# A change to a kernel

A Trainium2 kernel in Tile. Each change is traced through the code before it is run; then its result is given, and at the end why.

## The inputs

From the reference program:

~~~python
kernel_name = 'mk_conv_attn_hybrid_d2_conv_nchw256_2a61af'
~~~

The reference program's inputs, by name, type and shape:

~~~text
x: float32 [8, 256, 32, 32]
L0_conv_norm1_w: float32 [256]
L0_conv_norm1_b: float32 [256]
L0_conv_norm2_w: float32 [256]
L0_conv_norm2_b: float32 [256]
L0_conv_gamma1: float32 [256, 1, 1]
L0_conv_gamma2: float32 [256, 1, 1]
L0_conv_qkv_w: float32 [512, 256]
L0_conv_qkv_g: float32 [512]
L0_conv_qkv_b: float32 [512]
L0_conv_qkv_m: float32 [512]
L0_conv_qkv_v: float32 [512]
L0_conv_pe_w: float32 [256, 1, 3, 3]
L0_conv_pe_g: float32 [256]
L0_conv_pe_b: float32 [256]
L0_conv_pe_m: float32 [256]
L0_conv_pe_v: float32 [256]
L0_conv_proj_w: float32 [256, 256]
L0_conv_proj_g: float32 [256]
L0_conv_proj_b: float32 [256]
L0_conv_proj_m: float32 [256]
L0_conv_proj_v: float32 [256]
L0_conv_pi_w: float32 [1024, 256]
L0_conv_dw_w: float32 [1024, 1, 3, 3]
L0_conv_fft_p: float32 [256, 1, 1, 8, 5]
L0_conv_po_w: float32 [256, 512]
L1_attn_WQ: float32 [256, 256]
L1_attn_WK: float32 [256, 256]
L1_attn_WV: float32 [256, 256]
L1_ffn_Wr: float32 [256, 8]
L1_ffn_br: float32 [8]
L1_ffn_W1: float32 [8, 256, 256]
L1_ffn_b1: float32 [8, 256]
L1_ffn_g1: float32 [8, 256]
L1_ffn_be1: float32 [8, 256]
L1_ffn_m1: float32 [8, 256]
L1_ffn_v1: float32 [8, 256]
L1_ffn_W2: float32 [8, 256, 256]
L1_ffn_b2: float32 [8, 256]
L1_ffn_g2: float32 [8, 256]
L1_ffn_be2: float32 [8, 256]
L1_ffn_m2: float32 [8, 256]
L1_ffn_v2: float32 [8, 256]
L1_ffn_Wo: float32 [8, 256, 256]
L1_ffn_bo: float32 [8, 256]
~~~

## The kernel

This version passes the check below. Parts that the changes do not touch are left out, as marked.

~~~python
import math
from contextlib import ExitStack
import concourse.bass as bass
import concourse.tile as tile
from concourse import mybir
from concourse.masks import make_identity
from concourse._compat import with_exitstack
F32 = mybir.dt.float32
F32R = mybir.dt.float32r
BF16 = mybir.dt.bfloat16
AF = mybir.ActivationFunctionType
ALU = mybir.AluOpType
AX = mybir.AxisListType
PSUM = bass.MemoryType.PSUM
DRAM = bass.MemoryType.DRAM
P = 128
B, C, H, W = 8, 256, 32, 32
N = H * W
HALF = 512
KC = C // P
NH, KD, HD = 4, 32, 64
HID = 2 * C
NE = 8
PS = 8
NT = N // P
QC = 256
BAND = PS * W
BN_EPS = 1e-5
RMS_EPS = 1e-6
LN_EPS = 1e-5
A_EPS = 1e-9
MOE_EPS = 1e-3
_VEC = [
    ("n1w", 2), ("n1b", 2), ("n2w", 2), ("n2b", 2), ("gam1", 2), ("gam2", 2),
    ("qkv_g", 4), ("qkv_b", 4), ("qkv_m", 4), ("qkv_v", 4),
    ("pe_g", 2), ("pe_b", 2), ("pe_m", 2), ("pe_v", 2),
    ("proj_g", 2), ("proj_b", 2), ("proj_m", 2), ("proj_v", 2),
    ("pe_w", 18), ("dw_w", 72),
    ("b1", 16), ("g1", 16), ("be1", 16), ("m1", 16), ("v1", 16),
    ("b2", 16), ("g2", 16), ("be2", 16), ("m2", 16), ("v2", 16),
    ("bo", 16),
]
_VOFF = {}
_n = 0
for _name, _w in _VEC:
# ... lines 46 to 51 stand in the diff
    tc: tile.TileContext,
    x: bass.AP,
    vecs: bass.AP,
    qkv_wT: bass.AP,
    proj_wT: bass.AP,
    pi_wT: bass.AP,
    po_wT: bass.AP,
    fft_pT: bass.AP,
    wqT: bass.AP,
    wkT: bass.AP,
    wvT: bass.AP,
    wr: bass.AP,
    br: bass.AP,
    w1: bass.AP,
    w2: bass.AP,
    wo: bass.AP,
    c_dft: bass.AP,
    c_idft: bass.AP,
    c_sel: bass.AP,
    out: bass.AP,
):
    nc = tc.nc
    xv = x.rearrange("b (k p) h w -> b p k (h w)", p=P)
    ov = out.rearrange("b (k p) h w -> b p k (h w)", p=P)
    const = ctx.enter_context(tc.tile_pool(name="const", bufs=1))
    dram = ctx.enter_context(tc.tile_pool(name="dram", bufs=1, space=DRAM))
    small = ctx.enter_context(tc.tile_pool(name="small", bufs=4))
    vec = const.tile([P, NVEC], F32, name="vec")
    nc.sync.dma_start(vec, vecs)
    def col(name, i=0, n=1):
        o, w = _VOFF[name]
        assert i + n <= w
        return vec[:, o + i : o + i + n]
    def cols(name):
        return col(name, 0, _VOFF[name][1])
    ident = const.tile([P, P], F32, name="ident")
    make_identity(nc, ident)
    mean_c = const.tile([P, P], F32, name="mean_c")
    nc.gpsimd.memset(mean_c, 1.0 / C)
    def const_col(val, name):
        c = const.tile([P, 1], F32, tag=name, name=name)
        nc.gpsimd.memset(c, val)
        return c
    eps_bn = const_col(BN_EPS, "eps_bn")
    eps_rms = const_col(RMS_EPS, "eps_rms")
    eps_ln = const_col(LN_EPS, "eps_ln")
    eps_moe = const_col(MOE_EPS, "eps_moe")
    def bn_fold(g, b, m, v, eps, name, extra=None):
        n = _VOFF[g][1]
        s = const.tile([P, n], F32, tag=f"{name}_s", name=f"{name}_s")
        o = const.tile([P, n], F32, tag=f"{name}_o", name=f"{name}_o")
        nc.scalar.activation(s, cols(v), AF.Sqrt, bias=eps)
        nc.vector.reciprocal(s, s)
        nc.vector.tensor_mul(s, s, cols(g))
        if extra is None:
            nc.vector.tensor_mul(o, cols(m), s)
            nc.vector.tensor_sub(o, cols(b), o)
        else:
            nc.vector.tensor_sub(o, cols(extra), cols(m))
            nc.vector.tensor_mul(o, o, s)
            nc.vector.tensor_add(o, o, cols(b))
        return s, o
    def transpose_rows(p, width, pT, q0, ps_t):
        nj = width // P
        for j0 in range(0, nj, 4):
            jn = min(4, nj - j0)
            tp = ps_t.tile([P, 4, P], F32, tag="tp", name="tp")
# ... lines 119 to 124 stand in the diff
        wpool = l0.enter_context(tc.tile_pool(name="w0", bufs=1))
        one = l0.enter_context(tc.tile_pool(name="one0", bufs=1))
        two = l0.enter_context(tc.tile_pool(name="two0", bufs=2))
        ps_s = l0.enter_context(tc.tile_pool(name="ps_s0", bufs=2, space=PSUM))
        ps_o = l0.enter_context(tc.tile_pool(name="ps_o0", bufs=1, space=PSUM))
        ps_m = l0.enter_context(tc.tile_pool(name="ps_m0", bufs=2, space=PSUM))
        def load_x(b):
            t[b] = two.tile([P, KC, N], F32, tag="t", name="t", bufs=3)
            nc.sync.dma_start(t[b], xv[b])
        load_x(0)
        qkvw = wpool.tile([P, KC, 2 * C], F32, name="qkvw")
        nc.sync.dma_start(qkvw, qkv_wT.rearrange("(k p) o -> p k o", p=P))
        projw = wpool.tile([P, KC, C], F32, name="projw")
        nc.sync.dma_start(projw, proj_wT.rearrange("(k p) o -> p k o", p=P))
        piw = wpool.tile([P, KC, 2 * HID], F32, name="piw")
        nc.sync.dma_start(piw, pi_wT.rearrange("(k p) o -> p k o", p=P))
        pow_ = wpool.tile([P, HID // P, C], F32, name="pow_")
        nc.sync.dma_start(pow_, po_wT.rearrange("(k p) o -> p k o", p=P))
        dft = wpool.tile([P, P], F32, name="dft")
        nc.sync.dma_start(dft, c_dft)
        idft = wpool.tile([P, P], F32, name="idft")
        nc.sync.dma_start(idft, c_idft)
        load_x(1)
        nf = PS * (PS // 2 + 1)
        filt = wpool.tile([P, 2, C], F32, name="filt")
        with tc.tile_pool(name="fset", bufs=1) as fset:
            sel = fset.tile([nf, P], F32, name="sel")
            nc.sync.dma_start(sel, c_sel)
            fp = fset.tile([nf, C], F32, name="fp")
            nc.sync.dma_start(fp, fft_pT)
            fps = ps_m.tile([P, HALF], F32, tag="mm", name="fps")
# ... lines 156 to 168 stand in the diff
        nc.gpsimd.memset(pick, 0.0)
        nc.gpsimd.affine_select(
            out=pick, in_=pick, compare_op=ALU.not_equal, fill=1.0, base=0,
            pattern=[[-1, NH], [0, P]], channel_multiplier=1,
        )
        nc.gpsimd.tensor_copy(pick_m, pick)
        pickr = one.tile([P, NH, HD], F32, tag="full", name="pickr")
        nc.gpsimd.memset(pickr, 0.0)
        for half in range(2):
            nc.gpsimd.affine_select(
                out=pickr, in_=pickr, compare_op=ALU.not_equal, fill=1.0, base=-(4 + 4 * half),
# ... lines 180 to 190 stand in the diff
            return p
        vpad = [padded(f"vpad{i}") for i in range(KC)]
        hpad = [padded(f"hpad{i}") for i in range(2)]
# ... lines 194 to 404 stand in the diff
        nc.sync.dma_start(t[b], t_d[b])
    zpool = ctx.enter_context(tc.tile_pool(name="z", bufs=1))
    wm = ctx.enter_context(tc.tile_pool(name="wm", bufs=1))
    z = [zpool.tile([P, KC, N], F32, tag=f"z{b}", name=f"z{b}") for b in range(B)]
    wrs = wm.tile([P, KC, NE], F32, name="wrs")
    nc.sync.dma_start(wrs, wr.rearrange("(k p) e -> p k e", p=P))
    brs = wm.tile([1, NE], F32, name="brs")
    nc.sync.dma_start(brs, br)
    ones1 = wm.tile([1, P], F32, name="ones1")
    nc.gpsimd.memset(ones1, 1.0)
    wT = wm.tile([NE, N], F32, name="wT")
    def layer_norm(b, work, ps_m):
        for h in range(2):
            hs = slice(h * HALF, (h + 1) * HALF)
            mu = ps_m.tile([P, HALF], F32, tag="mm", name="mu")
            for k in range(KC):
                nc.tensor.matmul(mu, mean_c, t[b][:, k, hs], start=(k == 0), stop=(k == KC - 1))
            sq = work.tile([P, KC, HALF], F32, tag="sq", name="sq")
            for k in range(KC):
                nc.vector.tensor_sub(z[b][:, k, hs], t[b][:, k, hs], mu)
                nc.gpsimd.tensor_mul(sq[:, k, :], z[b][:, k, hs], z[b][:, k, hs])
            var = ps_m.tile([P, HALF], F32, tag="mm", name="var")
            for k in range(KC):
                nc.tensor.matmul(var, mean_c, sq[:, k, :], start=(k == 0), stop=(k == KC - 1))
            r = work.tile([P, HALF], F32, tag="r", name="r")
            nc.scalar.activation(r, var, AF.Sqrt, bias=eps_ln)
            nc.vector.reciprocal(r, r)
            for k in range(KC):
                nc.vector.tensor_mul(z[b][:, k, hs], z[b][:, k, hs], r)
    with ExitStack() as l1:
        wpool = l1.enter_context(tc.tile_pool(name="w1", bufs=1))
        one = l1.enter_context(tc.tile_pool(name="one1", bufs=1))
        two = l1.enter_context(tc.tile_pool(name="two1", bufs=2))
        ps_s = l1.enter_context(tc.tile_pool(name="ps_s1", bufs=2, space=PSUM))
        ps_t = l1.enter_context(tc.tile_pool(name="ps_t1", bufs=2, space=PSUM))
        ps_m = l1.enter_context(tc.tile_pool(name="ps_m1", bufs=2, space=PSUM))
        ws = []
        for nm_, src in (("wq", wqT), ("wk", wkT), ("wv", wvT)):
            w_ = wpool.tile([P, KC, C], F32, tag=nm_, name=nm_)
            nc.sync.dma_start(w_, src.rearrange("(k p) o -> p k o", p=P))
            ws.append(w_)
        wq_s, wk_s, wv_s = ws
        feat = wpool.tile([P, KC, N], F32, name="feat")
        def causal_attention(b):
            layer_norm(b, one, ps_m)
            q = one.tile([P, KC, N], F32, tag="q", name="q")
            kk = one.tile([P, KC, N], F32, tag="k", name="kk")
            for g in range(KC):
                for h in range(2):
                    hs = slice(h * HALF, (h + 1) * HALF)
                    for w_, dst, sc in ((wq_s, q, 1.0 / math.sqrt(C)), (wk_s, kk, 1.0)):
                        pq = ps_m.tile([P, HALF], F32, tag="mm", name="pq1")
                        for k in range(KC):
                            nc.tensor.matmul(
                                pq, w_[:, k, g * P : (g + 1) * P], z[b][:, k, hs], start=(k == 0), stop=(k == KC - 1)
                            )
                        nc.scalar.activation(dst[:, g, hs], pq, AF.Copy, scale=sc)
            v = one.tile([P, NT, C], F32, tag="v", name="v")
            for j in range(0, NT, 2):
                pv = ps_m.tile([P, 2, C], F32, tag="mm", name="pv")
                for i in range(2):
                    js = slice((j + i) * P, (j + i + 1) * P)
                    for k in range(KC):
                        nc.tensor.matmul(pv[:, i, :], z[b][:, k, js], wv_s[:, k, :], start=(k == 0), stop=(k == KC - 1))
                nc.vector.tensor_copy(v[:, j : j + 2, :], pv)
            for qc in range(N // QC):
                nq = QC // P
                pT = one.tile([P, NT, QC], F32, tag="pT", name="pT1")
                for qt in range(nq):
                    i = qc * nq + qt
                    q0 = i * P
                    width = q0 + P
                    s = ps_s.tile([P, N], F32, tag="s", name="s1")
                    for h in range(2):
                        hs = slice(h * HALF, (h + 1) * HALF)
                        for k in range(KC):
                            nc.tensor.matmul(
                                s[:, hs], q[:, k, q0 : q0 + P], kk[:, k, hs], start=(k == 0), stop=(k == KC - 1)
                            )
                    nm = small.tile([P, 1], F32, tag="nm", name="nm1")
                    nc.vector.tensor_reduce(nm, s, AX.X, ALU.max, negate=True)
                    pr = two.tile([P, N], F32, tag="pr", name="pr1")
                    nc.scalar.activation(pr[:, :width], s[:, :width], AF.Exp, bias=nm)
# ... lines 488 to 496 left out
                    sm = small.tile([P, 1], F32, tag="sm", name="sm1")
                    nc.vector.scalar_tensor_tensor(
                        pr[:, :width], s[:, :width], 0.0, pr[:, :width], ALU.not_equal, ALU.mult, accum_out=sm
                    )
                    rs = small.tile([P, 1], F32, tag="rs", name="rs1")
                    nc.vector.tensor_scalar_add(rs, sm, A_EPS)
                    nc.vector.reciprocal(rs, rs)
                    nc.gpsimd.tensor_scalar(pr[:, :width], pr[:, :width], rs, 1.0, ALU.mult, ALU.mult)
                    transpose_rows(pr, width, pT, qt * P, ps_t)
                po = ps_m.tile([P, KC, QC], F32, tag="mm", name="po1")
                nj = (qc + 1) * nq
                for g in range(KC):
                    for j in range(nj):
                        c0 = max(0, j * P - qc * QC)
                        nc.tensor.matmul(
                            po[:, g, c0:], v[:, j, g * P : (g + 1) * P], pT[:, j, c0:], start=(j == 0), stop=(j == nj - 1)
                        )
                tb = t[b][:, :, qc * QC : (qc + 1) * QC]
                nc.vector.tensor_add(tb, tb, po)
        for b in range(B):
            causal_attention(b)
            layer_norm(b, one, ps_m)
# ... lines 519 to 522 left out
        nc.vector.tensor_scalar_mul(feat, feat, 1.0 / B)
        pwT = ps_s.tile([NE, N], F32, tag="s", name="pwT")
        for i in range(NT):
            lg = ps_m.tile([P, NE], F32, tag="mm", name="lg")
# ... lines 527 to 529 left out
            nm = small.tile([P, 1], F32, tag="nm", name="nmg")
            nc.vector.tensor_reduce(nm, lg, AX.X, ALU.max, negate=True)
            ge = small.tile([P, NE], F32, tag="ge", name="ge")
            sm = small.tile([P, 1], F32, tag="sm", name="smg")
            nc.scalar.activation(ge, lg, AF.Exp, bias=nm, accum_out=sm)
            rs = small.tile([P, 1], F32, tag="rs", name="rsg")
            nc.vector.reciprocal(rs, sm)
            nc.vector.tensor_scalar_mul(ge, ge, rs)
            nc.tensor.transpose(pwT[:, i * P : (i + 1) * P], ge, ident)
        nc.vector.tensor_copy(wT, pwT)
    with ExitStack() as l2:
        wp = l2.enter_context(tc.tile_pool(name="we", bufs=2))
        hp = l2.enter_context(tc.tile_pool(name="hp", bufs=2))
        ps = l2.enter_context(tc.tile_pool(name="ps2", bufs=8, space=PSUM))
        s1, o1 = bn_fold("g1", "be1", "m1", "v1", eps_moe, "bn1", extra="b1")
        s2, o2 = bn_fold("g2", "be2", "m2", "v2", eps_moe, "bn2", extra="b2")
        sel8 = hp.tile([NE, NE, P], F32, name="sel8", bufs=1)
# ... lines 547 to 556 left out
        for e in range(NE):
            w1s = wp.tile([P, KC, C], F32, tag="w1s", name="w1s")
            nc.sync.dma_start(w1s, w1[e].rearrange("(k p) o -> p k o", p=P))
            w2s = wp.tile([P, KC, C], F32, tag="w2s", name="w2s")
            nc.sync.dma_start(w2s, w2[e].rearrange("(k p) o -> p k o", p=P))
            wos = wp.tile([P, KC, C], F32, tag="wos", name="wos")
            nc.sync.dma_start(wos, wo[e].rearrange("(k p) o -> p k o", p=P))
            wb = wp.tile([P, N], F32, tag="wb", name="wb")
            for h in range(2):
                hs = slice(h * HALF, (h + 1) * HALF)
                pw = ps.tile([P, HALF], F32, tag="mm", name="pw")
                nc.tensor.matmul(pw, sel8[:, e, :], wT[:, hs], start=True, stop=True)
                nc.scalar.copy(wb[:, hs], pw)
            for b in range(B):
                for h in range(2):
                    hs = slice(h * HALF, (h + 1) * HALF)
                    def layer(dst, w_, src, sc, bi):
                        for g in range(KC):
                            pm = ps.tile([P, HALF], F32, tag="mm", name="pm")
                            for k in range(KC):
                                nc.tensor.matmul(
                                    pm, w_[:, k, g * P : (g + 1) * P], src[:, k, :], start=(k == 0), stop=(k == KC - 1)
                                )
                            c = KC * e + g
                            nc.scalar.activation(
                                dst[:, g, :], pm, AF.Relu, bias=bi[:, c : c + 1], scale=sc[:, c : c + 1]
                            )
                    h1 = hp.tile([P, KC, HALF], F32, tag="h1", name="h1")
                    layer(h1, w1s, z[b][:, :, hs], s1, o1)
                    h2 = hp.tile([P, KC, HALF], F32, tag="h2", name="h2")
                    layer(h2, w2s, h1, s2, o2)
                    for g in range(KC):
                        py = ps.tile([P, HALF], F32, tag="mm", name="pye")
                        for k in range(KC):
                            nc.tensor.matmul(
                                py, wos[:, k, g * P : (g + 1) * P], h2[:, k, :], start=(k == 0), stop=(k == KC - 1)
                            )
                        y = hp.tile([P, HALF], F32, tag="y", name="y", bufs=3)
                        nc.vector.scalar_tensor_tensor(
                            y, py, col("bo", KC * e + g), wb[:, hs], ALU.add, ALU.mult
                        )
                        nc.gpsimd.tensor_add(t[b][:, g, hs], t[b][:, g, hs], y)
# ... lines 599 to 604 left out
def _dft_constants(np):
    ps, nv = PS, PS // 2 + 1
    yy, xx = np.meshgrid(np.arange(ps), np.arange(ps), indexing="ij")
    basis, sel = [], []
    for v in range(nv):
        for u in range(ps):
            edge = v in (0, ps // 2)
            if edge and u > ps // 2:
                continue
            alone = edge and u in (0, ps // 2)
            row = np.zeros((ps, nv))
            row[u, v] += 0.5 if edge else 1.0
            if edge:
                row[(-u) % ps, v] += 0.5
            phase = 2.0 * np.pi * (u * yy + v * xx) / ps
            norm = np.sqrt((1.0 if alone else 2.0) / (ps * ps))
            basis.append(norm * np.cos(phase))
            sel.append(row)
            if not alone:
                basis.append(norm * np.sin(phase))
                sel.append(row)
    n = ps * ps
    basis, sel = np.stack(basis), np.stack(sel).reshape(n, ps * nv)
    dft = np.zeros((ps, 2, ps, 2, n))
    for k in range(2):
        dft[:, k, :, k, :] = basis.transpose(1, 2, 0)
    dft = dft.reshape(2 * n, 2 * n)
    sel = np.concatenate([sel, sel]).T
    return [np.ascontiguousarray(a, dtype=np.float32) for a in (dft, dft.T, sel)]
def kernel(**inputs):
# ... lines 635 to 637 left out
    from concourse import mybir as _mybir
    from concourse.bass_utils import run_bass_kernel_spmd as _run
    i = {k: _np.asarray(v) for k, v in inputs.items()}
    l0, l1 = "L0_conv_", "L1_ffn_"
    perm = _np.arange(C + 2 * NH * KD).reshape(NH, 2 * KD + HD)
    perm = _np.concatenate(
        [perm[:, :KD].reshape(-1), perm[:, KD : 2 * KD].reshape(-1), perm[:, 2 * KD :].reshape(-1)]
# ... lines 645 to 649 left out
    v = {
        "n1w": groups(i[l0 + "norm1_w"]), "n1b": groups(i[l0 + "norm1_b"]),
        "n2w": groups(i[l0 + "norm2_w"]), "n2b": groups(i[l0 + "norm2_b"]),
        "gam1": groups(i[l0 + "gamma1"]), "gam2": groups(i[l0 + "gamma2"]),
        "pe_w": taps(i[l0 + "pe_w"]), "dw_w": taps(i[l0 + "dw_w"]), "bo": groups(i[l1 + "bo"]),
# ... lines 655 to 662 left out
    dft, idft, sel = _dft_constants(_np)
    given = {
        "x": i["x"],
        "vecs": _np.concatenate([v[name] for name, _ in _VEC], axis=1),
# ... lines 667 to 670 left out
        "fft_pT": i[l0 + "fft_p"].reshape(C, -1).T,
# ... lines 672 to 679 left out
        "c_dft": dft,
        "c_idft": idft,
# ... lines 682 to 684 left out
    arrays, args = {}, []
    for name in _ARRAYS:
        a = _np.ascontiguousarray(given[name])
        arrays[f"in_{name}_dram"] = a
        args.append(nc.dram_tensor(f"in_{name}_dram", a.shape, _mybir.dt.from_np(a.dtype), kind="ExternalInput").ap())
    args.append(nc.dram_tensor("out_0_dram", (B, C, H, W), F32, kind="ExternalOutput").ap())
    with _tile.TileContext(nc) as tc:
        conv_attn_hybrid_kernel(tc, *args)
    r = _run(nc, [arrays], core_ids=[0])
    return r.results[0]["out_0_dram"]
~~~

## The check

Each version is built for the chip and then run in the instruction-level simulator with its race detector on. The run must end, and the outputs must be finite and agree with the reference within bounds. A version can fail by a data race, a semaphore race, a deadlock, NaN or inf, wrong values, a read of memory that it has not written, or a refusal by the build. The simulator fills memory that was never written with NaN and refuses most reads of bytes that still belong to an earlier tile. Tile gives a tile its slot at its first write; tiles of one tag take their slots in the order in which the code first writes them, while other ready work may be reordered; a deadlock over slots is found when the kernel is built.

## Change 1, to the kernel above

~~~diff
--- before.py
+++ after.py
@@ -46,6 +46,14 @@
     _VOFF[_name] = (_n, _w)
     _n += _w
 NVEC = _n
+class InOrder:
+    def __init__(self, tc, engine):
+        self._tc, self._engine = tc, engine
+    def __getattr__(self, name):
+        method = getattr(self._engine, name)
+        def call(*args, **kwargs):
+            return self._tc.keep_in_program_order(method(*args, **kwargs))
+        return call
 @with_exitstack
 def conv_attn_hybrid_kernel(
     ctx: ExitStack,
@@ -119,6 +127,7 @@
             for j in range(jn):
                 nc.tensor.transpose(tp[:, j, :], p[:, (j0 + j) * P : (j0 + j + 1) * P], ident)
             nc.scalar.copy(pT[:, j0 : j0 + jn, q0 : q0 + P], tp[:, :jn, :])
+    pe, act, dve, pool = (InOrder(tc, e) for e in (nc.tensor, nc.scalar, nc.vector, nc.gpsimd))
     t_d = [dram.tile([P, KC, N], F32, tag=f"td{b}", name=f"td{b}") for b in range(B)]
     t = [None] * B
     with ExitStack() as l0:
@@ -156,13 +165,34 @@
             nc.tensor.matmul(fps[:, :C], sel, fp, start=True, stop=True)
             nc.vector.tensor_copy(filt[:, 0, :], fps[:, :C])
             nc.vector.tensor_copy(filt[:, 1, :], fps[:, :C])
+        def through(w, bname, n, name):
+            ps = ps_m.tile([P, HALF], F32, tag="mm", name="thr")
+            for g in range(n):
+                for k in range(KC):
+                    nc.tensor.matmul(
+                        ps[:, g : g + 1], w[:, k, g * P : (g + 1) * P], col(bname, k), start=(k == 0), stop=(k == KC - 1)
+                    )
+            r = const.tile([P, n], F32, tag=name, name=name)
+            nc.vector.tensor_copy(r, ps[:, :n])
+            return r
         qkv_s, qkv_o = bn_fold("qkv_g", "qkv_b", "qkv_m", "qkv_v", eps_bn, "qkv")
+        qkv_n = through(qkvw, "n1b", 4, "qkv_n")
+        nc.vector.tensor_mul(qkv_n, qkv_n, qkv_s)
+        nc.vector.tensor_add(qkv_o, qkv_o, qkv_n)
         nc.vector.tensor_scalar_mul(qkv_s[:, 0:1], qkv_s[:, 0:1], KD ** -0.5)
         nc.vector.tensor_scalar_mul(qkv_o[:, 0:1], qkv_o[:, 0:1], KD ** -0.5)
         pe_s, pe_o = bn_fold("pe_g", "pe_b", "pe_m", "pe_v", eps_bn, "pe")
+        pe_w = const.tile([P, KC, 9], F32, name="pe_w")
+        for g in range(KC):
+            nc.vector.tensor_scalar_mul(pe_w[:, g, :], col("pe_w", 9 * g, 9), pe_s[:, g : g + 1])
         proj_s, proj_o = bn_fold("proj_g", "proj_b", "proj_m", "proj_v", eps_bn, "proj")
         nc.vector.tensor_mul(proj_s, proj_s, cols("gam1"))
         nc.vector.tensor_mul(proj_o, proj_o, cols("gam1"))
+        ng = HID // P
+        pi_o = through(piw, "n2b", 2 * ng, "pi_o")
+        dw_w = cols("dw_w").rearrange("p (g k) -> p g k", k=9)
+        dw_o = const.tile([P, 2 * ng], F32, name="dw_o")
+        nc.vector.tensor_mul(dw_o, pi_o, dw_w[:, :, 4])
         pick_m = wpool.tile([P, NH, P], F32R, name="pick_m")
         pick_r = wpool.tile([P, NH // 2, P], F32R, name="pick_r")
         pick = one.tile([P, NH, P], F32, tag="full", name="pick")
@@ -180,11 +210,8 @@
                 pattern=[[-1, NH], [0, HD]], channel_multiplier=1,
             )
         nc.gpsimd.tensor_copy(pick_r.rearrange("p a (b c) -> p (a b) c", c=HD), pickr)
-        stat = []
-        for i in range(2):
-            st = wpool.tile([P, N], F32R, name=f"stat{i}")
-            nc.gpsimd.memset(st.bitcast(F32), 0.0)
-            stat.append(st)
+        stat = wpool.tile([P, N], F32R, name="stat")
+        nc.gpsimd.memset(stat.bitcast(F32), 0.0)
         def padded(name):
             p = one.tile([P, H + 2, W + 2], F32, tag=name, name=name)
             nc.gpsimd.memset(p, 0.0)
@@ -194,211 +221,320 @@
         def interior(p, h):
             r = H // 2
             return p[:, 1 + h * r : 1 + (h + 1) * r, 1 : 1 + W]
-        def dwconv(dst, p, wname, g):
-            d3 = dst.rearrange("p (h w) -> p h w", w=W)
-            for k in range(9):
-                src = p[:, k // 3 : k // 3 + H, k % 3 : k % 3 + W]
-                wk = col(wname, 9 * g + k)
-                if k == 0:
-                    nc.vector.tensor_scalar_mul(d3, src, wk)
-                else:
-                    nc.vector.scalar_tensor_tensor(d3, src, wk, d3, ALU.mult, ALU.add)
-        def rms_norm(b, wname, bname):
-            xn = one.tile([P, KC, N], F32, tag="xn", name="xn")
+        def rows(ap):
+            return ap.rearrange("p (h w) -> p h w", w=W)
+        def tap(dst, p, w, k):
+            src = p[:, k // 3 : k // 3 + H, k % 3 : k % 3 + W]
+            dve.scalar_tensor_tensor(rows(dst), src, w[:, k : k + 1], rows(dst), ALU.mult, ALU.add)
+        OTHERS = (0, 1, 2, 3, 5, 6, 7, 8)
+        def rms_norm(b, wname, xn):
             for h in range(2):
                 hs = slice(h * HALF, (h + 1) * HALF)
-                sq = two.tile([P, KC, HALF], F32, tag="sq", name="sq", bufs=1)
-                for k in range(KC):
-                    nc.gpsimd.tensor_mul(sq[:, k, :], t[b][:, k, hs], t[b][:, k, hs])
+                sq = one.tile([P, KC, HALF], F32, tag="full", name="sq")
+                act.activation(sq, t[b][:, :, hs], AF.Square)
                 ms = ps_m.tile([P, HALF], F32, tag="mm", name="ms")
                 for k in range(KC):
-                    nc.tensor.matmul(ms, mean_c, sq[:, k, :], start=(k == 0), stop=(k == KC - 1))
-                r = two.tile([P, HALF], F32, tag="r", name="r", bufs=1)
-                nc.scalar.activation(r, ms, AF.Sqrt, bias=eps_rms)
-                nc.vector.reciprocal(r, r)
+                    pe.matmul(ms, mean_c, sq[:, k, :], start=(k == 0), stop=(k == KC - 1))
+                r = two.tile([P, HALF], F32, tag="rs", name="r")
+                act.activation(r, ms, AF.Sqrt, bias=eps_rms)
+                yield 2.0
+                dve.reciprocal(r, r)
                 for k in range(KC):
-                    nc.vector.tensor_mul(xn[:, k, hs], t[b][:, k, hs], r)
-                    nc.scalar.activation(
-                        xn[:, k, hs], xn[:, k, hs], AF.Identity, bias=col(bname, k), scale=col(wname, k)
-                    )
-            return xn
+                    dve.scalar_tensor_tensor(xn[:, k, hs], t[b][:, k, hs], col(wname, k), r, ALU.mult, ALU.mult)
+                yield 3.0
         def conv1x1(ps, w, o0, src, hs):
             for k in range(KC):
-                nc.tensor.matmul(
+                pe.matmul(
                     ps, w[:, k, o0 : o0 + P], src[:, k, hs], start=(k == 0), stop=(k == KC - 1)
                 )
-        def attention(b):
-            xn = rms_norm(b, "n1w", "n1b")
-            qst = one.tile([P, NH, N], F32R, tag="qst", name="qst")
-            kst = one.tile([P, NH, N], F32R, tag="kst", name="kst")
-            o = one.tile([P, KC, N], F32, tag="o", name="o")
-            for g in range(4):
-                full = one.tile([P, N], F32, tag="full", name="full") if g < 2 else o[:, g - 2, :]
-                for h in range(2):
-                    hs = slice(h * HALF, (h + 1) * HALF)
-                    pq = ps_m.tile([P, HALF], F32, tag="mm", name="pq")
-                    conv1x1(pq, qkvw, g * P, xn, hs)
-                    dst = full[:, hs]
-                    nc.scalar.activation(
-                        dst, pq, AF.Identity, bias=qkv_o[:, g : g + 1], scale=qkv_s[:, g : g + 1]
-                    )
-                    if g >= 2:
-                        nc.gpsimd.tensor_copy(interior(vpad[g - 2], h), dst.rearrange("p (h w) -> p h w", w=W))
-                if g < 2:
-                    hi = one.tile([P, N], F32R, tag="hi", name="hi")
-                    nc.gpsimd.tensor_copy(hi, full)
-                    lo = one.tile([P, N], F32R, tag="lo", name="lo")
-                    nc.gpsimd.tensor_sub(lo, full, hi.bitcast(F32))
-                    for r in range(4):
-                        src, dst = ((hi, lo, hi, lo)[r], qst) if g == 0 else ((hi, hi, lo, lo)[r], kst)
-                        for hd in range(NH):
-                            nc.sync.dma_start(
-                                dst[r * KD : (r + 1) * KD, hd, :].bitcast(F32), src[hd * KD : (hd + 1) * KD, :].bitcast(F32)
-                            )
-            vT = one.tile([P, NT, C], F32, tag="vT", name="vT")
+        att = {}
+        hid_of = {}
+        xn2 = {}
+        def qkv_group(b, g, dst):
+            for h in range(2):
+                hs = slice(h * HALF, (h + 1) * HALF)
+                pq = ps_m.tile([P, HALF], F32, tag="mm", name="pq")
+                conv1x1(pq, qkvw, g * P, att[b]["xn"], hs)
+                act.activation(dst[:, hs], pq, AF.Identity, bias=qkv_o[:, g : g + 1], scale=qkv_s[:, g : g + 1])
+                yield 1.7
+        def queries_keys(b):
+            att[b] = {"xn": one.tile([P, KC, N], F32, tag="xn", name="xn")}
+            yield from rms_norm(b, "n1w", att[b]["xn"])
+            for g in range(2):
+                full = one.tile([P, N], F32, tag="full", name="full")
+                yield from qkv_group(b, g, full)
+                hi = one.tile([P, N], F32R, tag=f"hi{g}", name="hi")
+                pool.tensor_copy(hi, full)
+                lo = one.tile([P, N], F32R, tag=f"lo{g}", name="lo")
+                pool.tensor_sub(lo, full, hi.bitcast(F32))
+                att[b][g] = (hi, lo)
+        def stack(b):
+            for g in range(2):
+                hi, lo = att[b][g]
+                name = ("qst", "kst")[g]
+                att[b][name] = st = one.tile([P, NH, N], F32R, tag=name, name=name)
+                for r in range(4):
+                    src = (hi, lo, hi, lo)[r] if g == 0 else (hi, hi, lo, lo)[r]
+                    for hd in range(NH):
+                        nc.sync.dma_start(
+                            st[r * KD : (r + 1) * KD, hd, :].bitcast(F32), src[hd * KD : (hd + 1) * KD, :].bitcast(F32)
+                        )
+        def values(b):
+            vT = att[b]["vT"] = one.tile([P, NT, C], F32, tag="vT", name="vT")
             for g in range(KC):
+                full = one.tile([P, N], F32, tag="full", name="vfull")
+                yield from qkv_group(b, 2 + g, full)
+                pool.tensor_copy(vpad[g][:, 1 : 1 + H, 1 : 1 + W], rows(full))
                 for j0 in range(0, NT, 4):
                     tp = ps_m.tile([P, 4, P], F32, tag="mm", name="tpv")
                     for j in range(4):
-                        nc.tensor.transpose(tp[:, j, :], o[:, g, (j0 + j) * P : (j0 + j + 1) * P], ident)
-                    nc.vector.tensor_copy(vT[:, j0 : j0 + 4, g * P : (g + 1) * P], tp)
+                        pe.transpose(tp[:, j, :], full[:, (j0 + j) * P : (j0 + j + 1) * P], ident)
+                    act.copy(vT[:, j0 : j0 + 4, g * P : (g + 1) * P], tp)
+                    yield 0.5
+        def v_conv(b):
+            o = att[b]["o"] = one.tile([P, KC, N], F32, tag="o", name="o")
             for g in range(KC):
-                dwconv(o[:, g, :], vpad[g], "pe_w", g)
-                nc.scalar.activation(
-                    o[:, g, :], o[:, g, :], AF.Identity, bias=pe_o[:, g : g + 1], scale=pe_s[:, g : g + 1]
-                )
-            yield
-            st = stat[b % 2]
+                mid = vpad[g][:, 1 : 1 + H, 1 : 1 + W]
+                act.activation(rows(o[:, g, :]), mid, AF.Identity, bias=pe_o[:, g : g + 1], scale=pe_w[:, g, 4:5])
+            for g in range(KC):
+                for k in OTHERS:
+                    tap(o[:, g, :], vpad[g], pe_w[:, g, :], k)
+                    yield 1.3
+        def maxima(b):
+            qst, kst = att[b]["qst"], att[b]["kst"]
             nq = HALF // P
-            for half in range(2):
-                tq = ps_m.tile([P, 4, P], F32, tag="mm", name="tq")
-                for i in range(nq):
-                    qt = half * nq + i
-                    qs = slice(qt * P, (qt + 1) * P)
-                    sg = small.tile([P, 3, NH], F32, tag="sg", name="sg")
-                    sm = small.tile([P, NH], F32, tag="sm", name="sm")
-                    for hd in range(NH):
-                        s = ps_s.tile([P, N], F32, tag="s", name="sa")
-                        for h in range(2):
-                            hs = slice(h * HALF, (h + 1) * HALF)
-                            nc.tensor.matmul(s[:, hs], qst[:, hd, qs], kst[:, hd, hs], start=True, stop=True)
-                        nm = sg[:, 0, hd : hd + 1]
-                        nc.vector.tensor_reduce(nm.bitcast(F32R), s, AX.X, ALU.max, negate=True)
-                        junk = two.tile([P, N], BF16, tag="junk", name="junk")
-                        nc.scalar.activation(junk, s, AF.Exp, bias=nm, accum_out=sm[:, hd : hd + 1])
-                    nc.vector.reciprocal(sm, sm)
-                    nc.vector.tensor_copy(sg[:, 1, :].bitcast(F32R), sm)
-                    nc.vector.tensor_sub(sg[:, 2, :].bitcast(F32R), sm, sg[:, 1, :])
-                    nc.tensor.transpose(tq[: 3 * NH, i, :], sg.rearrange("p a b -> p (a b)"), ident)
-                    yield
-                nc.vector.tensor_copy(
-                    st[: 3 * NH, half * HALF : (half + 1) * HALF].rearrange("p (a b) -> p a b", b=P), tq[: 3 * NH]
-                )
-            for half in range(2):
-                qs = slice(half * HALF, (half + 1) * HALF)
-                po = [ps_o.tile([P, HALF], F32, tag=f"po{i}", name=f"po{i}") for i in range(NH // 2)]
-                for j in range(NT):
-                    ks = slice(j * P, (j + 1) * P)
-                    for pair in range(NH // 2):
-                        s = ps_s.tile([P, 2, HALF], F32, tag="s", name="sb")
-                        for i in range(2):
-                            hd = 2 * pair + i
-                            nc.tensor.matmul(s[:, i, :], kst[:, hd, ks], qst[:, hd, qs], start=True, stop=False)
-                            nc.tensor.matmul(s[:, i, :], pick_m[:, hd, :], st[:, qs], start=False, stop=True)
-                        pT = two.tile([P, 2, HALF], F32, tag="pT", name="pT", bufs=3)
-                        nc.scalar.activation(pT, s, AF.Exp)
-                        for i in range(2):
-                            hd = 2 * pair + i
-                            nc.tensor.matmul(
-                                po[pair][i * HD : (i + 1) * HD, :],
-                                vT[:, j, hd * HD : (hd + 1) * HD],
-                                pT[:, i, :],
-                                start=(j == 0),
-                                stop=(j == NT - 1),
-                            )
-                    if j % 2:
-                        yield
+            tq = {}
+            late = []
+            def sums(qt, sg, sm):
+                half, i = divmod(qt, nq)
+                if i == 0:
+                    tq[half] = ps_o.tile([P, 4, P], F32, tag="po0", name="tq")
+                dve.reciprocal(sm, sm)
+                dve.tensor_copy(sg[:, 1, :].bitcast(F32R), sm)
+                dve.tensor_sub(sg[:, 2, :].bitcast(F32R), sm, sg[:, 1, :])
+                pe.transpose(tq[half][: 3 * NH, i, :], sg.rearrange("p a b -> p (a b)"), ident)
+                if i == nq - 1:
+                    dve.tensor_copy(
+                        stat[: 3 * NH, half * HALF : (half + 1) * HALF].rearrange("p (a b) -> p a b", b=P),
+                        tq[half][: 3 * NH],
+                    )
+            for qt in range(NT):
+                qs = slice(qt * P, (qt + 1) * P)
+                sg = small.tile([P, 3, NH], F32, tag="sg", name="sg")
+                sm = small.tile([P, NH], F32, tag="sm", name="sm")
+                for hd in range(NH):
+                    s = ps_s.tile([P, N], F32, tag="s", name="sa")
+                    for h in range(2):
+                        hs = slice(h * HALF, (h + 1) * HALF)
+                        pe.matmul(s[:, hs], qst[:, hd, qs], kst[:, hd, hs], start=True, stop=True)
+                    nm = sg[:, 0, hd : hd + 1]
+                    dve.tensor_reduce(nm.bitcast(F32R), s, AX.X, ALU.max, negate=True)
+                    act.activation(s, s, AF.Exp, bias=nm, accum_out=sm[:, hd : hd + 1])
+                    if hd == 1 and late:
+                        sums(*late.pop())
+                    yield 1.35
+                late.append((qt, sg, sm))
+            sums(*late.pop())
+        def attend(b, half):
+            qst, kst, vT = (att[b][n] for n in ("qst", "kst", "vT"))
+            qs = slice(half * HALF, (half + 1) * HALF)
+            po = [ps_o.tile([P, HALF], F32, tag=f"po{i}", name=f"po{i}") for i in range(NH // 2)]
+            def product(j, pair, pT):
+                for i in range(2):
+                    hd = 2 * pair + i
+                    pe.matmul(
+                        po[pair][i * HD : (i + 1) * HD, :],
+                        vT[:, j, hd * HD : (hd + 1) * HD],
+                        pT[:, i, :],
+                        start=(j == 0),
+                        stop=(j == NT - 1),
+                    )
+            late = None
+            rss = []
+            for j in range(NT):
+                ks = slice(j * P, (j + 1) * P)
                 for pair in range(NH // 2):
-                    rb = ps_m.tile([P, HALF], F32, tag="mm", name="rb")
-                    nc.tensor.matmul(rb, pick_r[:, pair, :], st[:, qs], start=True, stop=True)
-                    rs = two.tile([P, HALF], F32, tag="rs", name="rs", bufs=1)
-                    nc.scalar.copy(rs, rb)
-                    nc.vector.tensor_mul(rs, po[pair], rs)
-                    nc.vector.tensor_add(o[:, pair, qs], o[:, pair, qs], rs)
-            for g in range(KC):
-                for h in range(2):
-                    hs = slice(h * HALF, (h + 1) * HALF)
+                    s = ps_s.tile([P, 2, HALF], F32, tag="s", name="sb")
+                    for i in range(2):
+                        hd = 2 * pair + i
+                        pe.matmul(s[:, i, :], kst[:, hd, ks], qst[:, hd, qs], start=True, stop=False)
+                        pe.matmul(s[:, i, :], pick_m[:, hd, :], stat[:, qs], start=False, stop=True)
+                    pT = two.tile([P, 2, HALF], F32, tag="pT", name="pT")
+                    act.activation(pT, s, AF.Exp)
+                    if late:
+                        product(*late)
+                    late = (j, pair, pT)
+                    if j == NT - 2:
+                        rb = ps_m.tile([P, HALF], F32, tag="mm", name="rb")
+                        pe.matmul(rb, pick_r[:, pair, :], stat[:, qs], start=True, stop=True)
+                        rs = two.tile([P, HALF], F32, tag="rs", name="rs")
+                        act.copy(rs, rb)
+                        rss.append(rs)
+                    yield 1.8
+            product(*late)
+            o = att[b]["o"]
+            for pair, rs in enumerate(rss):
+                dve.tensor_mul(rs, po[pair], rs)
+                dve.tensor_add(o[:, pair, qs], o[:, pair, qs], rs)
+            yield 1.0
+        def project(b):
+            for h in range(2):
+                hs = slice(h * HALF, (h + 1) * HALF)
+                for g in range(KC):
                     pp = ps_m.tile([P, HALF], F32, tag="mm", name="pp")
-                    conv1x1(pp, projw, g * P, o, hs)
+                    conv1x1(pp, projw, g * P, att[b]["o"], hs)
                     a = two.tile([P, HALF], F32, tag="ev", name="a")
-                    nc.scalar.activation(
+                    act.activation(
                         a, pp, AF.Identity, bias=proj_o[:, g : g + 1], scale=proj_s[:, g : g + 1]
                     )
-                    nc.gpsimd.tensor_add(t[b][:, g, hs], t[b][:, g, hs], a)
-        def ffn(b):
-            xn = rms_norm(b, "n2w", "n2b")
-            yield
-            ng = HID // P
-            hid = []
+                    pool.tensor_add(t[b][:, g, hs], t[b][:, g, hs], a)
+                    yield 1.7
+        def norm2(b):
+            xn2[b] = one.tile([P, KC, N], F32, tag="xn2", name="xn2")
+            yield from rms_norm(b, "n2w", xn2[b])
+        def open_group(b, n):
+            pad = hpad[n % 2]
+            if n < ng:
+                dst = two.tile([P, N], F32, tag="hid", name="x1", bufs=ng + 1)
+            else:
+                dst = two.tile([P, N], F32, tag="conv", name="conv", bufs=3)
+            for h in range(2):
+                hs = slice(h * HALF, (h + 1) * HALF)
+                ph = ps_m.tile([P, HALF], F32, tag="mm", name="ph")
+                conv1x1(ph, piw, n * P, xn2[b], hs)
+                act.activation(interior(pad, h), rows(ph), AF.Identity, bias=pi_o[:, n : n + 1])
+                act.activation(dst[:, hs], ph, AF.Identity, bias=dw_o[:, n : n + 1], scale=dw_w[:, n, 4:5])
+            return pad, dst
+        def hidden(b, lead):
+            cur = None
+            for i, us in enumerate(lead):
+                if i == 11:
+                    cur = open_group(b, 0)
+                yield us
+            if cur is None:
+                cur = open_group(b, 0)
+            hid = hid_of[b] = {"h": [], "out": [], "done": 0, "gelu": False}
+            for n in range(2 * ng):
+                pad, dst = cur
+                for i, k in enumerate(OTHERS):
+                    if i == 3 and n + 1 < 2 * ng:
+                        if n + 2 == 2 * ng:
+                            gelu(b)
+                        cur = open_group(b, n + 1)
+                    tap(dst, pad, dw_w[:, n, :], k)
+                    yield 1.3
+                hid["h"].append(dst)
+                gate(b)
+        def gate(b):
+            hid = hid_of[b]
+            if hid["gelu"]:
+                while ng + hid["done"] < len(hid["h"]):
+                    g = hid["done"]
+                    prod = two.tile([P, N], F32, tag="hid", name="hid", bufs=ng + 1)
+                    blocks = prod.rearrange("p (n k r c) -> p k n r c", r=PS, k=2, c=W // 2)
+                    a, b2 = (hid["h"][j].rearrange("p (n r k c) -> p k n r c", r=PS, k=2, c=W // 2) for j in (g, ng + g))
+                    for k in range(2):
+                        pool.tensor_mul(blocks[:, k], a[:, k], b2[:, k])
+                    hid["out"].append(prod)
+                    hid["done"] += 1
+        def gelu(b):
+            hid = hid_of[b]
+            if hid["gelu"]:
+                return
+            assert len(hid["h"]) >= ng
             for g in range(ng):
-                halves = []
-                for side in range(2):
-                    og = side * ng + g
-                    pad = hpad[side]
-                    for h in range(2):
-                        hs = slice(h * HALF, (h + 1) * HALF)
-                        ph = ps_m.tile([P, HALF], F32, tag="mm", name="ph")
-                        conv1x1(ph, piw, og * P, xn, hs)
-                        nc.scalar.copy(interior(pad, h), ph.rearrange("p (h w) -> p h w", w=W))
-                    dst = two.tile([P, N], F32, tag="conv", name="conv", bufs=3)
-                    dwconv(dst, pad, "dw_w", og)
-                    halves.append(dst.rearrange("p (n r k c) -> p k n r c", r=PS, k=2, c=W // 2))
-                    yield
-                act = two.tile([P, N], F32, tag="hid", name="hid", bufs=ng)
-                blocks = act.rearrange("p (n k r c) -> p k n r c", r=PS, k=2, c=W // 2)
-                for k in range(2):
-                    nc.scalar.activation(blocks[:, k], halves[0][:, k], AF.Gelu)
-                    nc.gpsimd.tensor_mul(blocks[:, k], blocks[:, k], halves[1][:, k])
-                hid.append(act)
-            for n in range(H // PS):
+                act.activation(hid["h"][g], hid["h"][g], AF.Gelu)
+            hid["gelu"] = True
+            gate(b)
+        def spectrum(b):
+            hid = hid_of[b]["out"]
+            nb = H // PS
+            def first(n):
                 pz = ps_m.tile([P, 2, C], F32, tag="mm", name="pz")
                 for k in range(2):
                     for g in range(ng):
-                        nc.tensor.matmul(
-                            pz[:, k, :], hid[g][:, (2 * n + k) * P : (2 * n + k + 1) * P], pow_[:, g, :], start=(g == 0), stop=(g == ng - 1)
-                        )
+                        blk = hid[g][:, (2 * n + k) * P : (2 * n + k + 1) * P]
+                        pe.matmul(pz[:, k, :], blk, pow_[:, g, :], start=(g == 0), stop=(g == ng - 1))
                 z = two.tile([P, 2, C], F32, tag="ev", name="zf")
-                nc.scalar.copy(z, pz)
+                act.copy(z, pz)
+                return z
+            def second(z):
                 pf = ps_m.tile([P, 2, C], F32, tag="mm", name="pf")
-                nc.tensor.matmul(pf, dft, z, start=True, stop=True)
-                gf = two.tile([P, 2, C], F32, tag="gf", name="gf")
-                nc.vector.tensor_mul(gf, pf, filt)
-                py = ps_m.tile([P, KC, PS, 2, W // 2], F32, tag="mm", name="py")
+                pe.matmul(pf, dft, z, start=True, stop=True)
+                gf = two.tile([P, 2, C], F32, tag="rs", name="gf")
+                dve.tensor_mul(gf, pf, filt)
+                return gf
+            def third(n, gf):
+                py = ps_o.tile([P, KC, PS, 2, W // 2], F32, tag="po1", name="py")
                 for g in range(KC):
                     for k in range(2):
-                        nc.tensor.matmul(
-                            py[:, g, :, k, :], gf[:, k, g * P : (g + 1) * P], idft, start=True, stop=True
-                        )
+                        pe.matmul(py[:, g, :, k, :], gf[:, k, g * P : (g + 1) * P], idft, start=True, stop=True)
                 for g in range(KC):
                     tb = t[b][:, g, n * BAND : (n + 1) * BAND]
-                    nc.vector.scalar_tensor_tensor(
+                    dve.scalar_tensor_tensor(
                         tb, py[:, g].rearrange("p r k c -> p (r k c)"), col("gam2", g), tb, ALU.mult, ALU.add
                     )
-                yield
-        for _ in attention(0):
-            pass
-        load_x(2)
-        for b in range(B):
-            steps = ffn(b)
-            if b + 1 < B:
-                for i, _ in enumerate(attention(b + 1)):
-                    if i % 4 != 3:
-                        next(steps, None)
-            for _ in steps:
-                pass
+            z, gf = {}, {}
+            for n in range(nb + 2):
+                if n < nb:
+                    z[n] = first(n)
+                    yield 3.5
+                if 1 <= n <= nb:
+                    gf[n - 1] = second(z.pop(n - 1))
+                    yield 0.9
+                if n >= 2:
+                    third(n - 2, gf.pop(n - 2))
+                    yield 0.9
             nc.sync.dma_start(t_d[b], t[b])
             if b + 3 < B:
                 load_x(b + 3)
+        def together(main, side, ratio):
+            a = s = 0.0
+            for us in main:
+                a += us
+                while side is not None and s < ratio * a:
+                    step = next(side, None)
+                    if step is None:
+                        side = None
+                    else:
+                        s += step
+            for _ in side or ():
+                pass
+        def stage_a(i):
+            if i >= 1:
+                yield from norm2(i - 1)
+            if i >= 2:
+                yield from spectrum(i - 2)
+        def stage_b(i):
+            yield from attend(i, 0)
+            if i + 1 < B:
+                yield from queries_keys(i + 1)
+            yield from attend(i, 1)
+            if i >= 1:
+                gelu(i - 1)
+            if i + 1 < B:
+                stack(i + 1)
+            yield from project(i)
+            if i + 1 < B:
+                yield from values(i + 1)
+        for _ in queries_keys(0):
+            pass
+        stack(0)
+        for _ in values(0):
+            pass
+        load_x(2)
+        for i in range(B):
+            together(maxima(i), stage_a(i), 0.8)
+            if i == 0:
+                together(stage_b(i), v_conv(i), 0.5)
+            else:
+                together(stage_b(i), hidden(i - 1, v_conv(i)), 1.2)
+        for _ in norm2(B - 1):
+            pass
+        together(hidden(B - 1, ()), spectrum(B - 2), 0.5)
+        gelu(B - 1)
+        for _ in spectrum(B - 1):
+            pass
     resid = ctx.enter_context(tc.tile_pool(name="resid", bufs=1))
     for b in range(B):
         t[b] = resid.tile([P, KC, N], F32, tag=f"t{b}", name=f"t{b}")
~~~

### Trace

1. The hunks in order:
   - An `InOrder` wrapper passes each result to `tc.keep_in_program_order`; `pe, act, dve, pool` are built from it.
   - `through` makes `qkv_n` and `pi_o`; `pe_w` and `dw_o` are folded.
   - `stat` becomes one tile.
   - The norm loses its bias, and its `sq` moves to tag "full".
   - q/k/v work is split into generators. `maxima` writes Exp back into PSUM `s`; `tq` goes to "po0".
   - The FFN is split into `hidden`, `gate`, `gelu` and `spectrum`. Tag "hid" has 5 slots, "conv" 3, and `py` uses "po1".
   - `together` interleaves two generators by estimated time.

2. Are the folded biases right? RMS now gives t·w·r. `qkv_n` is qkvwᵀ·n1b, multiplied by the unscaled `qkv_s` and added to `qkv_o` before the KD factor on column 0. For piw, `pi_o` is added to the interior only, so the padding stays zero. The centre tap is w4·ph + w4·pi_o, which is `dw_o`. Eight groups × 9 = 72 columns matches `dw_w`. The values agree.

3. Do the column groups in `through` destroy each other? All sit in one bank. The Trainium skill's PSUM page says a first matmul clears status bits and not data. Group g finishes both k steps before g+1 starts, so columns already finished keep their data.

4. Space, per partition:
   - w0: 4096+2048+8192+4096+512+512+2048+2048+1024+4096 = 28672.
   - one: full 4096, four pads 4·4624 = 18496, xn 8192, hi/lo 16384, qst/kst 32768, vT/o/xn2 24576; sum 104512.
   - two: t 24576, rs 4096, pT 8192, ev 4096, hid 20480, conv 12288; sum 73728.
   - These give 206912. Const is about 3050 (vec 1240, ident and mean_c 1024, small columns), small about 770, fset 1536, and pad rounding 64. Total about 212330, against about 208 KiB.
   - It is tight but fits. PSUM: 4 + 2 + 2 = 8 banks.

5. Are the new operands legal? `act.activation(s, s, AF.Exp, ...)` reads and writes fp32 PSUM on ScalarE, which is allowed. Pool ops touch only `full`, `hi`, `lo`, `vpad`, `a`, `t` and the hid tiles, all in SBUF. The VectorE op in `third` has one PSUM tensor.

6. `stat` and `tq` in `maxima`: sums(0) opens tq[0]; sums(3) copies it to `stat`; sums(4) opens tq[1] in the one "po0" slot, after the copy. sums(7) follows the loop, and `attend` comes later. The side generator uses only "po1". `sg` has 4 slots with at most two live. No cycle there.

7. Other shared tags:
   - "pT" has 2 slots; at each new pT only `late` is still held.
   - "rs" in `attend` holds two tiles from j = 6 to the end, while the side `hidden` uses none.
   - In `spectrum`, z[n] with z[n-1] fill "ev" and gf[n-1] with gf[n-2] fill "rs", two each.
   - "mm" tiles are consumed before every yield.
   - "full" is used by only one side of each `together`.

8. "conv" has 3 slots. Tiles for n = 4, 5, 6 fill them. At n = 6, i = 3, `gelu(b)` runs before `open_group(b, 7)`; `gate` then consumes 4 and 5, and slots free up. During a middle trip, prod0 takes the fifth "hid" slot, x1[0] is released after the multiply, and prod1 takes its place.

9. "hid" across batches: are the four `out` tiles gone before the next batch's x1 tiles? For i = 3, `stage_a(3)` runs `spectrum(1)` to its end under `maxima(3)`. Only then does `hidden(2, ...)` start under `stage_b(3)`. The order holds for every i in the loop, including i = 7, where `spectrum(5)` precedes `hidden(6)`.

10. After the loop the order differs: `together(hidden(B - 1, ()), spectrum(B - 2), 0.5)`. `hidden(6)` left four prod tiles in `hid_of[6]["out"]`, and their only readers are the `first(n)` matmuls of `spectrum(6)`. Each `first(n)` reads all four g, so none is released before `first(3)`.

11. That call by hand:
    - `lead` is empty, so `open_group(7, 0)` takes the fifth slot for x1[0]. All 5 are held.
    - Tap i=0 yields 1.3; 0 < 0.65, so the side runs `first(0)` and s = 3.5.
    - Taps i=1 and i=2 bring a to 3.9; 0.5·3.9 = 1.95 is below 3.5, so the side does not move.
    - At i=3, `open_group(7, 1)` comes. Its `dst` is a new "hid" tile, first written by the ScalarE `act.activation(dst[:, hs], ph, ...)`.
    - No slot is free: out[0..3] wait for `first(3)`, and x1[0] is needed by its remaining taps and by gelu.

12. Could later work run ahead and free a slot? ph for h=0 and h=1 hold both "mm" slots, and each is read by a blocked `dst` write. `first(1)` needs an "mm" slot for `pz`, in code order after both ph. The ScalarE copy of `pz` also stands behind the blocked activation, through `keep_in_program_order`. So `first(1)` waits for ph, ph for the x1[1] write, that write for a release after `first(3)`, and `first(3)` for `first(1)`. The cycle closes even if the wrapper's ordering is left out.

13. Weighing: arithmetic, space, PSUM banks and the tags of the main loop all close. The slot cycle in the tail call is fixed by counts, independent of timing, and is found when the kernel is built. The forecast is a deadlock over the five "hid" slots, with "mm" as the second link.

Verdict before the run: it deadlocks (chance of passing: 4 in 100).

### Result

The version deadlocked.

~~~text
DeadlockException: Deadlock detected!
Tile x1_7715 (needed by I-7720, InstActivation from kernel.py::55) is waiting for a slot of tag 'hid' of pool 'two0' (bufs=5); all of that tag's slots are held by hid_7593, hid_7633, hid_7655, hid_7666, x1_7690.
Tile pz_7729 (needed by I-7730, InstMatmult from kernel.py::55) is waiting for a slot of tag 'mm' of pool 'ps_m0' (bufs=2); all of that tag's slots are held by ph_7716, ph_7721.
If the tiles on a line above must be live at the same time, raise bufs= for their tag or give some of them another tag.
  line 827, in kernel: with _tile.TileContext(nc) as tc:
~~~

## Trying a fix

Steps 10 to 12 found this fault: hid_7593, hid_7633, hid_7655 and hid_7666 are the four `out` tiles of batch 6, x1_7690 is x1[0], x1_7715 is x1[1], and pz_7729 waits behind ph_7716 and ph_7721. The repair must issue `first(3)` before `open_group(7, 1)`.

~~~diff
--- before.py
+++ after.py
@@ -532,5 +532,6 @@
         for _ in norm2(B - 1):
             pass
-        together(hidden(B - 1, ()), spectrum(B - 2), 0.5)
+        for _ in hidden(B - 1, spectrum(B - 2)):
+            pass
         gelu(B - 1)
         for _ in spectrum(B - 1):
~~~

As `lead`, `spectrum(6)` yields 1+2+3+3+2+1 = 12 times, so index 11 comes after `third(3)`. Every reader of the four products is then issued before `open_group(7, 0)`, and "hid" can free them. No tile, tag or byte is added; "mm", "ev" and "rs" serve the spectrum alone before that point. What remains is a race or a wrong value that the deadlock hid; the main loop's orders recount cleanly, so passing is likely. Chance of passing: 88 in 100.

The patched version passed the check.

The run confirms that the deadlock is gone and that the rest of the change holds in the simulator; the patched version was not run on a chip. The patch cures the fault for the check. It gives up the tail's interleaving: all matmuls of `spectrum(6)` come before the first group of `hidden(7)`. That `first(3)` must be issued before `open_group(7, 1)` holds only while the tags and slot counts stay as they are; the message also names more slots or another tag, and the space sum of step 4 leaves no room for another "hid" slot of 4096 bytes. Within these slots, another place would be the ratio, raised from 0.5 until `first(3)` precedes `open_group(7, 1)`; no run tested that.

## Why change 1 failed

One tag's slots are handed out in code order, and each is freed only after its tile's last access, here a read; a tile whose slot depends on a reader that waits behind it never gets one. The rule comes from the check's terms and the message. Before the change, `ffn(b)` made and read its four products in one generator, and `for _ in steps:` drained it before the next batch's first "hid" tile.

On a chip. The build stops while the instructions are being ordered, so no program exists and nothing reaches a chip.

The trace in hindsight. Steps 10 to 12 hold and decided it. The recount of the quota (0.65, then 1.95 against 3.5) and of the space (206912 before const, small, fset and padding) agrees. Step 5's list of what Pool touches leaves out the "conv" tiles that `gate` reads as `b2`, which also lie in SBUF, so its conclusion stands. The patched version settles that the tight space sum fits, and that `Exp` written back into PSUM, and the "conv", "po0" and "hid" order of the main loop hold in the simulator.

To carry over. When generators are interleaved over tags with few slots, check every call that interleaves them, a tail call outside the loop included: count the tiles that earlier work still holds, and see whether their last reader comes, in code order, after the next tile of that tag.
